# A change to a kernel

A Trainium2 kernel in raw Bass. Each change is traced through the code before it is run; then its result is given, and at the end why.

## The inputs

From the reference program:

~~~python
kernel_name = 'mk_gnn_resnorm_d2_gnn_r64_f3cad3'
~~~

The reference program's inputs, by name, type and shape:

~~~text
x: float32 [100000, 128]
src: int32 [50000]
dst: int32 [50000]
edge_weight: float32 [50000]
L0_gnn_W1: float32 [128, 128]
L0_gnn_b1: float32 [128]
L0_gnn_W2: float32 [128, 128]
L0_gnn_b2: float32 [128]
L0_gnn_g1: float32 [128]
L0_gnn_beta1: float32 [128]
L0_gnn_g2: float32 [128]
L0_gnn_beta2: float32 [128]
L1_gnn_factors: float32 [50000, 128]
L1_gnn_Wm: float32 [256, 128]
L1_gnn_bm: float32 [128]
L1_gnn_Wc: float32 [256, 128]
L1_gnn_bc: float32 [128]
~~~

## The kernel

This version passes the check below. Parts that the changes do not touch are left out, as marked.

~~~python
from contextlib import ExitStack
import concourse.bass as bass
from concourse import mybir
F32 = mybir.dt.float32
BF16 = mybir.dt.bfloat16
F16 = mybir.dt.float16
I32 = mybir.dt.int32
ALU = mybir.AluOpType
ACT = mybir.ActivationFunctionType
N = 100000
E = 50000
FACTORS = 50000
D = 128
SLOTS = 4
GROUP = 128 * SLOTS
EPS = 1e-5
NODE_FULL, NODE_TAIL = N // GROUP, (N % GROUP) // SLOTS
EDGE_FULL, EDGE_TAIL = E // GROUP, (E % GROUP) // SLOTS
NODE_GROUPS, EDGE_GROUPS = NODE_FULL + 1, EDGE_FULL + 1
DEG_COLS = NODE_GROUPS * SLOTS
ZERO_ROWS = -(-(N + GROUP) // EDGE_GROUPS)
# ... lines 22 to 24 left out
DMA = 16
def wait(eng, sem, value):
    if not isinstance(value, int) or value > 0:
        eng.wait_ge(sem, value)
def sweep(eng, full, tail, *stages, unroll=2):
    def position(turn, slot):
        for lag, step in stages:
            g = turn * unroll + slot - lag
            if not isinstance(g, int):
                step(g, turn + (slot - lag) // unroll, (slot - lag) % unroll, 128)
            elif 0 <= g <= full:
                step(g, g // unroll, g % unroll, tail if g == full else 128)
    first = 1 - -max(lag for lag, _ in stages) // unroll
    for g in range(first * unroll):
        position(g // unroll, g % unroll)
    with eng.Fori(first, full // unroll) as turn:
        for slot in range(unroll):
            position(turn, slot)
    for g in range(full // unroll * unroll, full + 1 + max(lag for lag, _ in stages)):
        position(g // unroll, g % unroll)
def wait_apart(eng, C, *waits):
    waits = [(sem, v) for sem, v in waits if not isinstance(v, int) or v > 0]
    for sem, value in waits:
        eng.wait_ge(sem, value)
    if waits:
        eng.sem_inc(C["passed"], 1)
class Chain:
    def __init__(self, eng, sem):
        self.eng, self.sem, self.base, self.n, self.per = eng, sem, 0, 0, None
    def start(self, group):
        self.base, self.n = group * (self.per or 0), 0
    def link(self, ins, apart=None):
        ins.then_inc(self.sem, 1)
        self.n += 1
        if apart is None:
            self.eng.wait_ge(self.sem, self.base + self.n)
        else:
            wait_apart(self.eng, apart, (self.sem, self.base + self.n))
    def end(self):
        self.per = self.per or self.n
        assert self.n == self.per, (self.n, self.per)
def zero_group(sums, group):
    rows = sums[bass.ds(group * ZERO_ROWS, ZERO_ROWS), :]
    return rows.rearrange("r c -> (r c)").rearrange("(p n) -> p n", p=128)
def row_groups(x, group, partitions):
    rows = x[bass.ds(group * GROUP, partitions * SLOTS), :]
# ... lines 71 to 73 left out
def build(nc, x, src, dst, w, W1, b1, W2, b2, g1, beta1, g2, beta2, factors, Wm, bm, Wc, bc, out):
    top = ExitStack()
    with top:
        C = {}
# ... lines 78 to 91 left out
        for ph, deep in (("d", 2), ("e1", 4), ("e2", 4), ("e3", 4)):
            C[f"{ph}_gathered"] = [top.enter_context(nc.semaphore(f"{ph}_gathered{q}")) for q in range(deep)]
            C[f"{ph}_scattered"] = last = top.enter_context(nc.semaphore(f"{ph}_scattered"))
# ... lines 95 to 122 left out
def setup(nc, C, W1, W2, Wm, Wc, bm, bc, vectors):
    with ExitStack() as ctx:
        loaded = ctx.enter_context(nc.semaphore("setup_loaded"))
# ... lines 126 to 128 left out
        def _(sp):
            n = 0
            for name, part in (("W1", W1), ("W2", W2), ("Wm_i", Wm[0:D, :]), ("Wm_j", Wm[D:2 * D, :]),
                               ("Wc_x", Wc[0:D, :]), ("Wc_a", Wc[D:2 * D, :])):
                sp.dma_start(C[name][:, :], part).then_inc(loaded, DMA)
                n += 1
            sp.dma_start(C["bc_rows"][:, :], bc.partition_broadcast(3)).then_inc(loaded, DMA)
            sp.dma_start(C["bm_rows"][:, :], bm.partition_broadcast(128)).then_inc(loaded, DMA)
            n += 2
            for i, v in enumerate(vectors):
                sp.dma_start(C["vectors"][:, i:i + 1], v.rearrange("(n o) -> n o", o=1)).then_inc(loaded, DMA)
                n += 1
            sp.wait_ge(loaded, DMA * n)
# ... lines 142 to 159 left out
def split_bc(nc, C):
    with ExitStack() as ctx:
        one = lambda name, dt=F32: ctx.enter_context(nc.sbuf_tensor(f"bc_{name}", [3, D], dt))
# ... lines 163 to 166 left out
        def _(dve):
            ch = Chain(dve, chain_sem)
# ... lines 169 to 187 left out
def degrees(nc, C, dst, w, sums, factors, from_factor):
    HALF = DEG_COLS // 2
    with ExitStack() as ctx:
        one = lambda name, shape, dt=F32: ctx.enter_context(nc.sbuf_tensor("d_" + name, shape, dt))
        sb = lambda name, shape, dt=F32: [one(f"{name}{q}", shape, dt) for q in range(2)]
        ps = lambda name: [ctx.enter_context(nc.psum_tensor(f"d_{name}{q}", [128, GROUP], F32)) for q in range(2)]
        sem = lambda name: ctx.enter_context(nc.semaphore("d_" + name))
# ... lines 195 to 201 left out
        parts = one("parts", [128, 3, SLOTS])
# ... lines 203 to 205 left out
        positive, root = one("positive", [128, DEG_COLS]), one("root", [128, DEG_COLS])
        deg, ps_facT, ps_part = ps("deg"), ps("ps_facT"), ps("ps_part")
        loaded = [sem(f"loaded{q}") for q in range(2)]
        gathered = C["d_gathered"]
        stored = [sem(f"stored{q}") for q in range(2)]
        chain_sem, hot_ready, hot_used = sem("chain"), sem("hot_ready"), sem("hot_used")
        zero_ready, zeroed, rooted, clamped = sem("zero_ready"), sem("zeroed"), sem("rooted"), sem("clamped")
        fac_ready, turned, turned_out, mixed, part_ready = (
            sem(n) for n in ("fac_ready", "turned", "turned_out", "mixed", "part_ready"))
        block = ctx.enter_context(nc.Block())
        @block.sync
        def _(sp):
            def load(g, turn, q, P):
                wait(sp, hot_ready, g - 1)
                sp.dma_start(ids[q][0:P, :], item_groups(dst, g, P)).then_inc(loaded[q], DMA)
                sp.dma_start(ws[q][0:P, :], item_groups(w, g, P)).then_inc(loaded[q], DMA)
                sp.dma_start(zero_group(sums, g), C["zero"][:, :]).then_inc(zeroed, DMA)
            def store(g, turn, q, P):
# ... lines 224 to 226 left out
            sp.wait_ge(zeroed, DMA * EDGE_GROUPS)
# ... lines 228 to 230 left out
        def _(pool):
            def gather(g, turn, q, P):
                wait_apart(pool, C, (fac_ready, g + 1), (turned, g - 1))
                for s in range(SLOTS):
                    pool.indirect_dma_start(out=fac[q][0:P, s, :], out_offset=None, in_=factors,
                                            in_offset=bass.IndirectOffsetOnAxis(ap=fac_id[q][0:P, s:s + 1], axis=0))\
                        .then_inc(gathered[q], DMA)
            sweep(pool, EDGE_FULL, EDGE_TAIL, (0, gather))
        @block.scalar
        def _(act):
            def copy(g, turn, q, P):
                act.wait_ge(turned, g + 1)
                wait(act, mixed, g - 1)
                nc.scalar.copy(facT[q][:, 0:P * SLOTS], ps_facT[q][:, 0:P * SLOTS]).then_inc(turned_out, 1)
            sweep(act, EDGE_FULL, EDGE_TAIL, (0, copy))
            act.wait_ge(clamped, 1)
            nc.scalar.activation(root[:, :], C["dinv"][:, :], ACT.Sqrt).then_inc(rooted, 1)
        @block.vector
        def _(dve):
            ch = Chain(dve, chain_sem)
            nc.vector.memset(zero_b[:, :], 0.0).then_inc(zero_ready, 1)
            def hot(g, turn, q, P):
                ch.start(g)
                wait(dve, hot_ready, g)
                dve.wait_ge(loaded[q], 2 * DMA * turn + 2 * DMA)
# ... lines 256 to 294 left out
            nc.vector.memset(root[:, 0:1], 0.0).then_inc(clamped, 1)
# ... lines 296 to 299 left out
        def _(pe):
# ... lines 301 to 312 left out
            def turn_fac(g, turn, q, P):
                pe.wait_ge(gathered[q], SLOTS * DMA * turn + SLOTS * DMA)
# ... lines 315 to 330 left out
def with_dinv(nc, C, x, table):
    DEEP = 4
    with ExitStack() as ctx:
        rows = [ctx.enter_context(nc.sbuf_tensor(f"s_rows{q}", [128, SLOTS, D + 1], F32)) for q in range(DEEP)]
        xin = [ctx.enter_context(nc.sbuf_tensor(f"s_x{q}", [128, SLOTS, D], F32)) for q in range(DEEP)]
        loaded = [ctx.enter_context(nc.semaphore(f"s_loaded{q}")) for q in range(DEEP)]
        stored = [ctx.enter_context(nc.semaphore(f"s_stored{q}")) for q in range(DEEP)]
        done = ctx.enter_context(nc.semaphore("s_done"))
# ... lines 339 to 341 left out
        def _(sp):
            def load(g, turn, q, P):
                wait(sp, copied, g - DEEP + 1)
                sp.dma_start(xin[q][0:P], row_groups(x, g, P)).then_inc(loaded[q], DMA)
            sweep(sp, NODE_FULL, NODE_TAIL, (0, load), unroll=DEEP)
        @block.scalar
        def _(act):
            def store(g, turn, q, P):
                act.wait_ge(done, g + 1)
                act.wait_ge(copied, g + 1)
                act.dma_start(row_groups(table, g, P), rows[q][0:P]).then_inc(stored[q], DMA)
            sweep(act, NODE_FULL, NODE_TAIL, (0, store), unroll=DEEP)
# ... lines 354 to 356 left out
        def _(dve):
            def fill(g, turn, q, P):
                wait_apart(dve, C, (stored[q], DMA * turn))
                nc.vector.tensor_copy(rows[q][0:P, :, D], C["dinv"][0:P, bass.ds(g * SLOTS, SLOTS)]).then_inc(done, 1)
                dve.wait_ge(loaded[q], DMA * turn + DMA)
                nc.vector.tensor_copy(rows[q][0:P, :, 0:D], xin[q][0:P]).then_inc(copied, 1)
            sweep(dve, NODE_FULL, NODE_TAIL, (0, fill), unroll=DEEP)
def edges(nc, C, ph, kind, src, dst, w, table, sums, next_sums, x_src, from_factor):
    cols = D if kind == 3 else D + 1
    key_of = src if kind == 3 else dst
    LOADS = 6 if kind == 3 else 4
    DEEP = 4
    with ExitStack() as ctx:
        one = lambda name, shape, dt=F32: ctx.enter_context(nc.sbuf_tensor(f"{ph}_{name}", shape, dt))
        sb = lambda name, shape, dt=F32: [one(f"{name}{q}", shape, dt) for q in range(DEEP)]
        ps = lambda name: [ctx.enter_context(nc.psum_tensor(f"{ph}_{name}{q}", [128, GROUP], F32)) for q in range(2)]
        sem = lambda name: ctx.enter_context(nc.semaphore(f"{ph}_{name}"))
        from_id, key = sb("from", [128, SLOTS], I32), sb("key", [128, SLOTS], I32)
        keys, wt = sb("keys", [128, GROUP], I32), sb("w", [128, SLOTS])
        rows = sb("rows", [128, SLOTS, cols])
        equal = sb("equal", [128, SLOTS, GROUP])
# ... lines 378 to 403 stand in the diff
            var_ready, sd_ready, rstd_ready, v_ready = (sem(n) for n in ("var_ready", "sd_ready", "rstd_ready", "v_ready"))
            turned, turned_out, mixed = sem("turned"), sem("turned_out"), sem("mixed")
        bn = C["bn_rows2"] if kind == 3 else C["bn_rows1"]
        block = ctx.enter_context(nc.Block())
        @block.sync
        def _(sp):
            def load(g, turn, q, P):
                W = P * SLOTS
                wait(sp, equal_ready, g - DEEP + 1)
                if kind == 3:
                    wait(sp, rows_used, g - DEEP + 1)
                    wait(sp, mixed, g - DEEP + 1)
                sp.dma_start(from_id[q][0:P, :], item_groups(src, g, P)).then_inc(loaded[q], DMA)
                sp.dma_start(key[q][0:P, :], item_groups(key_of, g, P)).then_inc(loaded[q], DMA)
                sp.dma_start(wt[q][0:P, :], item_groups(w, g, P)).then_inc(loaded[q], DMA)
                sp.dma_start(keys[q][0:P, 0:W], key_of[bass.ds(g * GROUP, W)].partition_broadcast(P))\
                    .then_inc(loaded[q], DMA)
                if kind == 3:
                    sp.dma_start(xs[q][0:P], row_groups(x_src, g, P)).then_inc(loaded[q], DMA)
                    sp.dma_start(ff[q][0:P], row_groups(from_factor, g, P)).then_inc(loaded[q], DMA)
                if kind != 3:
                    sp.dma_start(zero_group(next_sums, g), C["zero"][:, :]).then_inc(zeroed, DMA)
            def keep_x(g, turn, q, P):
                sp.wait_ge(gathered[q], SLOTS * DMA * turn + SLOTS * DMA)
                sp.dma_start(row_groups(x_src, g, P), rows[q][0:P, :, 0:D]).then_inc(kept[q], DMA)
            sweep(sp, EDGE_FULL, EDGE_TAIL, (0, load), *([(3, keep_x)] if kind == 1 else []), unroll=DEEP)
            if kind != 3:
                sp.wait_ge(zeroed, DMA * EDGE_GROUPS)
            if kind == 1:
# ... lines 433 to 435 left out
        def _(pool):
            def gather(g, turn, q, P):
                if kind == 1:
                    wait_apart(pool, C, (loaded[q], LOADS * DMA * turn + LOADS * DMA), (combined, g - DEEP + 1),
                               (kept[q], DMA * turn))
                else:
                    wait_apart(pool, C, (loaded[q], LOADS * DMA * turn + LOADS * DMA), (rows_used, g - DEEP + 1))
                for s in range(SLOTS):
                    pool.indirect_dma_start(out=rows[q][0:P, s, :], out_offset=None, in_=table,
                                            in_offset=bass.IndirectOffsetOnAxis(ap=from_id[q][0:P, s:s + 1], axis=0))\
                        .then_inc(gathered[q], DMA)
            def scatter(g, turn, q, P):
                wait_apart(pool, C, (sum_ready, g + 1), (added_at, g + 1), (scattered, DMA * SLOTS * g))
                for s in range(SLOTS):
                    pool.indirect_dma_start(out=sums, out_offset=bass.IndirectOffsetOnAxis(ap=add_at[q][0:P, s:s + 1], axis=0),
                                            in_=summed[q][0:P, s, :], in_offset=None, compute_op=ALU.add)\
                        .then_inc(scattered, DMA)
            sweep(pool, EDGE_FULL, EDGE_TAIL, (0, gather), (5 if kind == 3 else 2, scatter), unroll=DEEP)
# ... lines 454 to 528 stand in the diff
                pe.wait_ge(v_ready, g + 1)
                wait(pe, turned_out, g - 1)
                for s in range(SLOTS):
                    last = nc.tensor.transpose(ps_vT[q % 2][:, s * P:(s + 1) * P], v[q][0:P, s, :], C["ident"][0:P, 0:P])
                last.then_inc(turned, 1)
            def mix(g, turn, q, P):
                pe.wait_ge(turned_out, g + 1)
                wait(pe, msg_ready, g - 1)
                for s in range(SLOTS):
                    o = ps_msg[q % 2][0:P, s * D:(s + 1) * D]
# ... lines 539 to 541 left out
            def combine(g, turn, q, P):
                if kind == 1:
                    pe.wait_ge(gathered[q], SLOTS * DMA * turn + SLOTS * DMA)
                    m_rows = rows[q]
                elif kind == 2:
                    pe.wait_ge(rows_used, g + 1)
                    m_rows = msg[q]
                else:
                    pe.wait_ge(msg_ready, g + 1)
                    m_rows = msg[q]
                pe.wait_ge(equal_ready, g + 1)
                wait(pe, sum_ready, g - 1)
                for m in range(SLOTS):
                    for s in range(SLOTS):
                        last = nc.tensor.matmul(ps_sum[q % 2][0:P, m * D:(m + 1) * D],
                                                equal[q][0:P, s, m:P * SLOTS:SLOTS], m_rows[0:P, s, 0:D],
                                                start=(s == 0), stop=(s == SLOTS - 1))
                last.then_inc(combined, 1)
            sweep(pe, EDGE_FULL, EDGE_TAIL, *([(0, turn_v), (1, combine), (0, mix)] if kind == 3 else [(0, combine)]),
# ... lines 561 to 569 stand in the diff
                    last = nc.scalar.activation(v[q][0:P, s, :], y[q][0:P, s, :], ACT.Identity,
                                                bias=shift_n[q][0:P, s:s + 1], scale=rstd[q][0:P, s:s + 1])
                last.then_inc(v_ready, 1)
            def copy_v(g, turn, q, P):
                act.wait_ge(turned, g + 1)
                wait(act, mixed, g - DEEP + 1)
                nc.scalar.copy(vT[q][:, 0:P * SLOTS], ps_vT[q % 2][:, 0:P * SLOTS]).then_inc(turned_out, 1)
            def copy_msg(g, turn, q, P):
                act.wait_ge(mixed, g + 1)
                wait(act, combined, g - DEEP + 1)
                nc.scalar.activation(msg[q][0:P].rearrange("p s c -> p (s c)"), ps_msg[q % 2][0:P, :], ACT.Relu)\
                    .then_inc(msg_ready, 1)
            def copy_sum(g, turn, q, P):
# ... lines 583 to 589 stand in the diff
    in_cols, out_cols = (D, D + 1) if kind == 1 else (D + 1, D)
    W_in = C["W1"] if kind == 1 else C["W2"]
    with ExitStack() as ctx:
        one = lambda name, shape, dt=F32: ctx.enter_context(nc.sbuf_tensor(f"{ph}_{name}", shape, dt))
        sb = lambda name, shape, dt=F32: [one(f"{name}{q}", shape, dt) for q in range(DEEP)]
        ps = lambda name: [ctx.enter_context(nc.psum_tensor(f"{ph}_{name}{q}", [128, GROUP], F32)) for q in range(2)]
        sem = lambda name: ctx.enter_context(nc.semaphore(f"{ph}_{name}"))
        rows, sin = sb("rows", [128, SLOTS, in_cols]), sb("sin", [128, SLOTS, D])
        a, z, res = sb("a", [128, SLOTS, D]), sb("z", [128, SLOTS, D]), sb("res", [128, SLOTS, out_cols])
        zT, hT = sb("zT", [128, GROUP]), sb("hT", [128, GROUP])
        ps_zT, ps_hT, ps_h = ps("ps_zT"), ps("ps_hT"), ps("ps_h")
        loaded = [sem(f"loaded{q}") for q in range(DEEP)]
        stored = [sem(f"stored{q}") for q in range(DEEP)]
        a_chain, z_chain, a_ready, z_ready, stats_done = (
            sem(n) for n in ("a_chain", "z_chain", "a_ready", "z_ready", "stats_done"))
        z_turned, z_copied, mixed, h_copied, h_turned, res_ready, dinv_ready = (
            sem(n) for n in ("z_turned", "z_copied", "mixed", "h_copied", "h_turned", "res_ready", "dinv_ready"))
        block = ctx.enter_context(nc.Block())
        def dinv_of(g, P):
            return C["dinv"][0:P, bass.ds(g * SLOTS, SLOTS)].unsqueeze(2).to_broadcast([P, SLOTS, D])
        @block.sync
        def _(sp):
            def load(g, turn, q, P):
                wait(sp, a_ready, g - DEEP + 1)
                wait(sp, z_ready, g - DEEP + 1)
                sp.dma_start(rows[q][0:P], row_groups(table, g, P)).then_inc(loaded[q], DMA)
                sp.dma_start(sin[q][0:P], row_groups(sums, g, P)).then_inc(loaded[q], DMA)
            def store(g, turn, q, P):
                sp.wait_ge(res_ready, g + 1)
                sp.dma_start(row_groups(out, g, P), res[q][0:P]).then_inc(stored[q], DMA)
            sweep(sp, NODE_FULL, NODE_TAIL, (0, load), (6, store), unroll=DEEP)
# ... lines 621 to 623 left out
        def _(pool):
            ch = Chain(pool, a_chain)
            def first(g, turn, q, P):
                ch.start(g)
                pool.wait_ge(loaded[q], 2 * DMA * turn + 2 * DMA)
                wait(pool, z_ready, g - DEEP + 1)
                if kind == 1:
                    nc.gpsimd.tensor_tensor(a[q][0:P], rows[q][0:P], dinv_of(g, P), ALU.mult).then_inc(a_ready, 1)
                else:
                    ch.link(nc.gpsimd.tensor_tensor(a[q][0:P], rows[q][0:P, :, 0:D],
                                                    C["bn_rows1"][0:P, 0:1, :].to_broadcast([P, SLOTS, D]), ALU.mult))
                    nc.gpsimd.tensor_tensor(a[q][0:P], a[q][0:P],
                                            C["bn_rows1"][0:P, 1:2, :].to_broadcast([P, SLOTS, D]), ALU.add)\
                        .then_inc(a_ready, 1)
                ch.end()
            sweep(pool, NODE_FULL, NODE_TAIL, (0, first), unroll=DEEP)
        @block.vector
        def _(dve):
            ch = Chain(dve, z_chain)
            def to_z(g, turn, q, P):
                ch.start(g)
                dve.wait_ge(a_ready, g + 1)
                dve.wait_ge(loaded[q], 2 * DMA * turn + 2 * DMA)
# ... lines 647 to 652 left out
                nc.vector.tensor_tensor(z[q][0:P], z[q][0:P], dinv_of(g, P), ALU.mult).then_inc(z_ready, 1)
                ch.end()
            def stats(g, turn, q, P):
                dve.wait_ge(mixed, g + 1)
                nc.vector.bn_stats(C["stats"][:, bass.ds(g * 6, 6)], ps_hT[q % 2][:, 0:P * SLOTS]).then_inc(stats_done, 1)
                if kind == 1:
                    wait_apart(dve, C, (stored[q], DMA * turn))
                    nc.vector.tensor_copy(res[q][0:P, :, D], C["dinv"][0:P, bass.ds(g * SLOTS, SLOTS)])\
                        .then_inc(dinv_ready, 1)
            sweep(dve, NODE_FULL, NODE_TAIL, (0, to_z), (2, stats), unroll=DEEP)
        @block.tensor
        def _(pe):
# ... lines 665 to 683 left out
            sweep(pe, NODE_FULL, NODE_TAIL, (3, turn_h), (1, mix), (0, turn_z), unroll=DEEP)
        @block.scalar
        def _(act):
            def copy_h(g, turn, q, P):
# ... lines 688 to 690 left out
                nc.scalar.copy(hT[q][:, 0:P * SLOTS], ps_hT[q % 2][:, 0:P * SLOTS]).then_inc(h_copied, 1)
            def copy_z(g, turn, q, P):
                act.wait_ge(z_turned, g + 1)
                wait(act, mixed, g - DEEP + 1)
                nc.scalar.copy(zT[q][:, 0:P * SLOTS], ps_zT[q % 2][:, 0:P * SLOTS]).then_inc(z_copied, 1)
            def copy_rows(g, turn, q, P):
                act.wait_ge(h_turned, g + 1)
                if kind == 1:
                    act.wait_ge(dinv_ready, g + 1)
                wait(act, stored[q], DMA * turn)
                nc.scalar.copy(res[q][0:P, :, 0:D], ps_h[q % 2][0:P, :].rearrange("p (s c) -> p s c", c=D))\
# ... lines 702 to 708 stand in the diff
        sb = lambda name, shape, dt=F32: [one(f"{name}{q}", shape, dt) for q in range(DEEP)]
        ps = lambda name, banks=1: [ctx.enter_context(nc.psum_tensor(f"{ph}_{name}{q}", [128, banks, GROUP], F32))
                                    for q in range(2)]
        sem = lambda name: ctx.enter_context(nc.semaphore(f"{ph}_{name}"))
        rows, sin, xin = (sb(n, [128, SLOTS, D]) for n in ("rows", "sin", "xin"))
        a, y, v, h, y2, res = (sb(n, [128, SLOTS, D]) for n in ("a", "y", "v", "h", "y2", "res"))
        both = sb("both", [128, 2, GROUP])
        st, st2 = sb("st", [128, SLOTS, 6]), sb("st2", [128, SLOTS, 6])
        mv, mv2 = sb("mv", [128, SLOTS, 2]), sb("mv2", [128, SLOTS, 2])
        sd, rstd, off, sd2, rstd2, off2 = (sb(n, [128, SLOTS]) for n in ("sd", "rstd", "off", "sd2", "rstd2", "off2"))
# ... lines 719 to 726 stand in the diff
        block = ctx.enter_context(nc.Block())
        @block.sync
        def _(sp):
            def load(g, turn, q, P):
                wait(sp, y_ready, g - DEEP + 1)
                wait(sp, turned, g - DEEP + 1)
                sp.dma_start(rows[q][0:P], row_groups(table, g, P)).then_inc(loaded[q], DMA)
                sp.dma_start(sin[q][0:P], row_groups(sums, g, P)).then_inc(loaded[q], DMA)
                sp.dma_start(xin[q][0:P], row_groups(x, g, P)).then_inc(loaded[q], DMA)
            def store(g, turn, q, P):
# ... lines 737 to 743 stand in the diff
        def _(pool):
            ch = Chain(pool, pool_chain)
            def scale(g, turn, q, P):
                ch.start(g)
                pool.wait_ge(loaded[q], 3 * DMA * turn + 3 * DMA)
                wait(pool, y_ready, g - DEEP + 1)
                ch.link(nc.gpsimd.tensor_tensor(a[q][0:P], rows[q][0:P],
                                                C["bn_rows2"][0:P, 0:1, :].to_broadcast([P, SLOTS, D]), ALU.mult))
                nc.gpsimd.tensor_tensor(a[q][0:P], a[q][0:P],
                                        C["bn_rows2"][0:P, 1:2, :].to_broadcast([P, SLOTS, D]), ALU.add)\
                    .then_inc(a_ready, 1)
                ch.end()
            def norm_out(g, turn, q, P):
                wait_apart(pool, C, (norm2, g + 1), (stored[q], DMA * turn))
                for s in range(POOL_SLOTS):
# ... lines 759 to 813 stand in the diff
                pe.wait_ge(v_ready, g + 1)
                pe.wait_ge(loaded[q], 3 * DMA * turn + 3 * DMA)
                wait(pe, copied, g - 1)
                for s in range(SLOTS):
                    nc.tensor.transpose(ps_both[q % 2][:, 0, s * P:(s + 1) * P], v[q][0:P, s, :], C["ident"][0:P, 0:P])
                for s in range(SLOTS):
                    last = nc.tensor.transpose(ps_both[q % 2][:, 1, s * P:(s + 1) * P], sin[q][0:P, s, :], C["ident"][0:P, 0:P])
                last.then_inc(turned, 1)
            def mix(g, turn, q, P):
                pe.wait_ge(copied, g + 1)
# ... lines 824 to 831 left out
            sweep(pe, NODE_FULL, NODE_TAIL, (1, mix), (0, turn_both), unroll=DEEP)
        @block.scalar
        def _(act):
            def relu(g, turn, q, P):
                act.wait_ge(mixed, g + 1)
                wait(act, y2_ready, g - DEEP + 1)
                nc.scalar.activation(h[q][0:P].rearrange("p s c -> p (s c)"), ps_out[q % 2][0:P, 0, :], ACT.Relu)\
                    .then_inc(h_ready, 1)
            def root1(g, turn, q, P):
                act.wait_ge(var, g + 1)
                nc.scalar.activation(sd[q][0:P, :], mv[q][0:P, :, 1], ACT.Sqrt, bias=C["eps"][0:P, :]).then_inc(root, 1)
            def root_2(g, turn, q, P):
                act.wait_ge(var2, g + 1)
                nc.scalar.activation(sd2[q][0:P, :], mv2[q][0:P, :, 1], ACT.Sqrt, bias=C["eps"][0:P, :]).then_inc(root2, 1)
            def norm_v(g, turn, q, P):
                act.wait_ge(norm1, g + 1)
                wait(act, turned, g - DEEP + 1)
                wait(act, y2_ready, g - DEEP + 1)
                for s in range(SLOTS):
                    last = nc.scalar.activation(v[q][0:P, s, :], y[q][0:P, s, :], ACT.Identity,
                                                bias=off[q][0:P, s:s + 1], scale=rstd[q][0:P, s:s + 1])
                last.then_inc(v_ready, 1)
            def copy(g, turn, q, P):
                act.wait_ge(turned, g + 1)
                wait(act, mixed, g - DEEP + 1)
                nc.scalar.copy(both[q][:, :, 0:P * SLOTS], ps_both[q % 2][:, :, 0:P * SLOTS]).then_inc(copied, 1)
            def norm_rest(g, turn, q, P):
                act.wait_ge(norm2, g + 1)
                wait(act, stored[q], DMA * turn)
                for s in range(POOL_SLOTS, SLOTS):
# ... lines 862 to 869 stand in the diff
        mv = one("mv", [D, 2])
        sd = one("sd", [D, 1])
        ss = one("ss", [D, 2])
        mb = one("mb", [D, 1])
        wide = one("wide", [D, 2, 128])
        pr = ctx.enter_context(nc.psum_tensor(f"{ph}_ps", [128, 2 * D], F32))
        sem = lambda name: ctx.enter_context(nc.semaphore(f"{ph}_{name}"))
        chain_sem, var_ready, sd_ready, wide_ready, rows_ready = (sem(n) for n in ("chain", "var", "sd", "wide", "rows"))
        block = ctx.enter_context(nc.Block())
        b, gamma, beta = (C["vectors"][:, first + i:first + i + 1] for i in range(3))
        @block.vector
        def _(dve):
            ch = Chain(dve, chain_sem)
            ch.start(0)
            nc.vector.bn_aggr(mv[:, :], C["stats"][:, :]).then_inc(var_ready, 1)
            dve.wait_ge(sd_ready, 1)
            ch.link(nc.vector.reciprocal(sd[:, :], sd[:, :]))
            ch.link(nc.vector.tensor_tensor(mb[:, :], mv[:, 0:1], b, ALU.add))
            ch.link(nc.vector.tensor_tensor(ss[:, 0:1], gamma, sd[:, :], ALU.mult))
            ch.link(nc.vector.tensor_tensor(mb[:, :], b, mb[:, :], ALU.subtract))
            ch.link(nc.vector.tensor_tensor(mb[:, :], mb[:, :], ss[:, 0:1], ALU.mult))
            ch.link(nc.vector.tensor_tensor(ss[:, 1:2], mb[:, :], beta, ALU.add))
            nc.vector.tensor_copy(wide[:, :, :], ss[:, :].unsqueeze(2).to_broadcast([D, 2, 128])).then_inc(wide_ready, 1)
# ... lines 893 to 895 left out
        def _(act):
            act.wait_ge(var_ready, 1)
            nc.scalar.activation(sd[:, :], mv[:, 1:2], ACT.Sqrt, bias=C["eps"][:, :]).then_inc(sd_ready, 1)
# ... lines 899 to 922 left out
~~~

## The check

Each version is built for the chip and then run in the instruction-level simulator with its race detector on. The run must end, and the outputs must be finite and agree with the reference within bounds. A version can fail by a data race, a semaphore race, a deadlock, NaN or inf, wrong values, a read of memory that it has not written, or a refusal by the build. The simulator fills memory that was never written with NaN and refuses most reads of bytes that still belong to an earlier tile. The race detector takes semaphore waits and drains, with what follows from them, as order. Queue order serves between TensorE's matmuls and transposes, except in the row-tile case below; on another engine it does not order a compute instruction's write after an earlier compute instruction's read, whatever the distance. It also counts as data races, when nothing orders them, two engines on one PSUM bank and 32-partition quadrant, reads included; two matmuls from different row tiles of one tiling mode into one bank and quadrant; and two Pool instructions in which different Q7 cores both read or both write the same 16 partitions, the cores being counted from each operand's start partition. A wait on an engine's compute instruction covers its earlier compute instructions. Most reads of SBUF or PSUM bytes last written under another tensor's name are refused, padding included.

## Change 1, to the kernel above

~~~diff
--- before.py
+++ after.py
@@ -378,26 +378,27 @@
         add_at = sb("add_at", [128, SLOTS], I32)
         summed = sb("summed", [128, SLOTS, D])
         junk = one("junk", [128, SLOTS, GROUP], BF16)
-        key_f = sb("key_f", [128, SLOTS])
-        before, away, coef = (one(n, [128, SLOTS]) for n in ("before", "away", "coef"))
+        key_f, before, away, coef = (sb(n, [128, SLOTS]) for n in ("key_f", "before", "away", "coef"))
         ps_sum = ps("ps_sum")
         loaded = [sem(f"loaded{q}") for q in range(DEEP)]
         gathered, scattered = C[f"{ph}_gathered"], C[f"{ph}_scattered"]
-        place_chain, equal_chain, equal_ready, rows_used = (
-            sem(n) for n in ("place_chain", "equal_chain", "equal_ready", "rows_used"))
+        key_ready, before_ready, away_ready, equal_ready = (
+            sem(n) for n in ("key_ready", "before_ready", "away_ready", "equal_ready"))
         combined, sum_ready, added_at = sem("combined"), sem("sum_ready"), sem("added_at")
         if kind == 1:
             kept = [sem(f"kept{q}") for q in range(DEEP)]
         if kind != 3:
-            zeroed = sem("zeroed")
+            zeroed, coef_ready = sem("zeroed"), sem("coef_ready")
         if kind >= 2:
             msg = sb("msg", [128, SLOTS, D])
-            msg_ready, norm_chain = sem("msg_ready"), sem("norm_chain")
+            normed = msg
+            scaled, shifted, rows_used = sem("scaled"), sem("shifted"), sem("rows_used")
         if kind == 3:
             xs, ff = sb("xs", [128, SLOTS, D]), sb("ff", [128, SLOTS, D])
             y = sb("y", [128, SLOTS, D])
             st, mv = sb("st", [128, SLOTS, 6]), sb("mv", [128, SLOTS, 2])
-            scales_chain = sem("scales_chain")
+            normed, msg_ready = y, sem("msg_ready")
+            st_ready, inverse_ready = sem("st_ready"), sem("inverse_ready")
             sd, rstd, shift_n = sb("sd", [128, SLOTS]), sb("rstd", [128, SLOTS]), sb("shift_n", [128, SLOTS])
             v, vT = sb("v", [128, SLOTS, D]), sb("vT", [128, GROUP])
             ps_vT, ps_msg = ps("ps_vT"), ps("ps_msg")
@@ -454,75 +455,86 @@
             pool.wait_ge(scattered, DMA * SLOTS * EDGE_GROUPS)
         @block.vector
         def _(dve):
-            ch_place, ch_equal = Chain(dve, place_chain), Chain(dve, equal_chain)
-            def place(g, turn, q, P):
+            def float_key(g, turn, q, P):
+                dve.wait_ge(loaded[q], LOADS * DMA * turn + LOADS * DMA)
+                wait(dve, added_at, g - DEEP + 1)
+                wait(dve, equal_ready, g - DEEP + 1)
+                nc.vector.tensor_copy(key_f[q][0:P, :], key[q][0:P, :])
+                nc.vector.tensor_tensor(away[q][0:P, :], C["spare"][0:P, :], key[q][0:P, :], ALU.subtract)\
+                    .then_inc(key_ready, 1)
+            def count_before(g, turn, q, P):
                 W = P * SLOTS
-                ch_place.start(g)
-                wait(dve, added_at, g)
-                dve.wait_ge(loaded[q], LOADS * DMA * turn + LOADS * DMA)
-                nc.vector.tensor_copy(key_f[q][0:P, :], key[q][0:P, :])
-                ch_place.link(nc.vector.tensor_tensor(away[0:P, :], C["spare"][0:P, :], key[q][0:P, :], ALU.subtract))
+                dve.wait_ge(key_ready, g + 1)
+                wait(dve, before_ready, g)
                 for s in range(SLOTS):
                     last = nc.vector.scalar_tensor_tensor(junk[0:P, s, 0:W], keys[q][0:P, 0:W], key_f[q][0:P, s:s + 1],
                                                           C["earlier"][0:P, s, 0:W], ALU.is_equal, ALU.mult,
-                                                          accum_out=before[0:P, s:s + 1])
-                ch_place.link(last)
-                ch_place.link(nc.vector.scalar_tensor_tensor(away[0:P, :], before[0:P, :], 0.0, away[0:P, :], ALU.is_gt,
-                                                             ALU.mult))
+                                                          accum_out=before[q][0:P, s:s + 1])
+                last.then_inc(before_ready, 1)
+            def keep_away(g, turn, q, P):
+                dve.wait_ge(before_ready, g + 1)
+                nc.vector.scalar_tensor_tensor(away[q][0:P, :], before[q][0:P, :], 0.0, away[q][0:P, :], ALU.is_gt,
+                                               ALU.mult).then_inc(away_ready, 1)
+            def place(g, turn, q, P):
+                dve.wait_ge(away_ready, g + 1)
                 wait(dve, scattered, DMA * SLOTS * (g - DEEP + 1))
-                nc.vector.tensor_tensor(add_at[q][0:P, :], away[0:P, :], key[q][0:P, :], ALU.add).then_inc(added_at, 1)
-                ch_place.end()
+                nc.vector.tensor_tensor(add_at[q][0:P, :], away[q][0:P, :], key[q][0:P, :], ALU.add).then_inc(added_at, 1)
+            def coefficient(g, turn, q, P):
+                dve.wait_ge(gathered[q], SLOTS * DMA * turn + SLOTS * DMA)
+                wait(dve, equal_ready, g - DEEP + 1)
+                nc.vector.tensor_tensor(coef[q][0:P, :], wt[q][0:P, :], rows[q][0:P, :, D], ALU.mult)\
+                    .then_inc(coef_ready, 1)
             def equality(g, turn, q, P):
                 W = P * SLOTS
-                ch_equal.start(g)
+                dve.wait_ge(key_ready, g + 1)
                 if kind != 3:
-                    wait(dve, equal_ready, g)
-                    dve.wait_ge(gathered[q], SLOTS * DMA * turn + SLOTS * DMA)
-                    ch_equal.link(nc.vector.tensor_tensor(coef[0:P, :], wt[q][0:P, :], rows[q][0:P, :, D], ALU.mult))
+                    dve.wait_ge(coef_ready, g + 1)
                 wait(dve, combined, g - DEEP + 1)
                 for s in range(SLOTS):
                     last = nc.vector.tensor_scalar(equal[q][0:P, s, 0:W], keys[q][0:P, 0:W], key_f[q][0:P, s:s + 1],
-                                                   None if kind == 3 else coef[0:P, s:s + 1], ALU.is_equal,
+                                                   None if kind == 3 else coef[q][0:P, s:s + 1], ALU.is_equal,
                                                    *(() if kind == 3 else (ALU.mult,)))
                 last.then_inc(equal_ready, 1)
-                ch_equal.end()
-            if kind == 1:
-                sweep(dve, EDGE_FULL, EDGE_TAIL, (0, place), (0, equality), unroll=DEEP)
-                return
-            ch_norm = Chain(dve, norm_chain)
-            def norm(g, turn, q, P):
-                to = msg[q][0:P] if kind == 2 else y[q][0:P]
-                ch_norm.start(g)
+            def scale_rows(g, turn, q, P):
                 dve.wait_ge(gathered[q], SLOTS * DMA * turn + SLOTS * DMA)
                 wait(dve, combined if kind == 2 else v_ready, g - DEEP + 1)
-                ch_norm.link(nc.vector.tensor_tensor(to, rows[q][0:P, :, 0:D], bn[0:P, 0:1, :].to_broadcast([P, SLOTS, D]),
-                                                     ALU.mult))
-                ch_norm.link(nc.vector.tensor_tensor(to, to, bn[0:P, 1:2, :].to_broadcast([P, SLOTS, D]), ALU.add))
+                nc.vector.tensor_tensor(normed[q][0:P], rows[q][0:P, :, 0:D], bn[0:P, 0:1, :].to_broadcast([P, SLOTS, D]),
+                                        ALU.mult).then_inc(scaled, 1)
+            def shift_rows(g, turn, q, P):
+                dve.wait_ge(scaled, g + 1)
+                nc.vector.tensor_tensor(normed[q][0:P], normed[q][0:P], bn[0:P, 1:2, :].to_broadcast([P, SLOTS, D]),
+                                        ALU.add).then_inc(shifted, 1)
+            def relu_rows(g, turn, q, P):
+                dve.wait_ge(shifted, g + 1)
                 if kind == 2:
-                    nc.vector.tensor_scalar(to, to, 0.0, None, ALU.max).then_inc(rows_used, 1)
-                    ch_norm.end()
-                    return
-                nc.vector.scalar_tensor_tensor(to, to, 0.0, xs[q][0:P], ALU.max, ALU.add).then_inc(rows_used, 1)
+                    nc.vector.tensor_scalar(normed[q][0:P], normed[q][0:P], 0.0, None, ALU.max).then_inc(rows_used, 1)
+                else:
+                    nc.vector.scalar_tensor_tensor(y[q][0:P], y[q][0:P], 0.0, xs[q][0:P], ALU.max, ALU.add)\
+                        .then_inc(rows_used, 1)
+            def stats(g, turn, q, P):
                 dve.wait_ge(rows_used, g + 1)
                 for s in range(SLOTS):
                     last = nc.vector.bn_stats(st[q][0:P, s, :], y[q][0:P, s, :])
-                ch_norm.link(last, apart=C)
+                last.then_inc(st_ready, 1)
+            def variance(g, turn, q, P):
+                wait_apart(dve, C, (st_ready, g + 1))
                 for s in range(SLOTS):
                     last = nc.vector.bn_aggr(mv[q][0:P, s, :], st[q][0:P, s, :])
                 last.then_inc(var_ready, 1)
-                ch_norm.end()
-            if kind == 2:
-                sweep(dve, EDGE_FULL, EDGE_TAIL, (0, place), (0, equality), (0, norm), unroll=DEEP)
-                return
-            ch_scales = Chain(dve, scales_chain)
-            def scales(g, turn, q, P):
-                ch_scales.start(g)
+            def invert(g, turn, q, P):
                 dve.wait_ge(sd_ready, g + 1)
-                ch_scales.link(nc.vector.reciprocal(rstd[q][0:P, :], sd[q][0:P, :]))
+                nc.vector.reciprocal(rstd[q][0:P, :], sd[q][0:P, :]).then_inc(inverse_ready, 1)
+            def mean_shift(g, turn, q, P):
+                dve.wait_ge(inverse_ready, g + 1)
                 nc.vector.scalar_tensor_tensor(shift_n[q][0:P, :], mv[q][0:P, :, 0], -1.0, rstd[q][0:P, :], ALU.mult,
                                                ALU.mult).then_inc(rstd_ready, 1)
-                ch_scales.end()
-            sweep(dve, EDGE_FULL, EDGE_TAIL, (2, equality), (0, norm), (1, place), (0, scales), unroll=DEEP)
+            steps = {
+                1: [(0, float_key), (0, coefficient), (0, count_before), (0, equality), (0, keep_away), (0, place)],
+                2: [(0, float_key), (0, scale_rows), (0, count_before), (0, shift_rows), (0, keep_away), (0, coefficient),
+                    (0, relu_rows), (0, place), (0, equality)],
+                3: [(1, invert), (0, scale_rows), (1, mean_shift), (1, float_key), (0, shift_rows), (1, count_before),
+                    (0, relu_rows), (1, keep_away), (2, equality), (0, stats), (1, place), (0, variance)]}[kind]
+            sweep(dve, EDGE_FULL, EDGE_TAIL, *steps, unroll=DEEP)
         @block.tensor
         def _(pe):
             def turn_v(g, turn, q, P):
@@ -561,9 +573,10 @@
                   unroll=DEEP)
         @block.scalar
         def _(act):
-            def norm_v(g, turn, q, P):
+            def root(g, turn, q, P):
                 act.wait_ge(var_ready, g + 1)
                 nc.scalar.activation(sd[q][0:P, :], mv[q][0:P, :, 1], ACT.Sqrt, bias=C["eps"][0:P, :]).then_inc(sd_ready, 1)
+            def norm_v(g, turn, q, P):
                 act.wait_ge(rstd_ready, g + 1)
                 wait(act, turned, g - DEEP + 1)
                 for s in range(SLOTS):
@@ -583,7 +596,7 @@
                 act.wait_ge(combined, g + 1)
                 wait(act, scattered, DMA * SLOTS * (g - DEEP + 1))
                 nc.scalar.copy(summed[q][0:P].rearrange("p s c -> p (s c)"), ps_sum[q % 2][0:P, :]).then_inc(sum_ready, 1)
-            sweep(act, EDGE_FULL, EDGE_TAIL, *([(0, norm_v), (2, copy_sum), (1, copy_msg), (0, copy_v)] if kind == 3 else
+            sweep(act, EDGE_FULL, EDGE_TAIL, *([(0, root), (1, norm_v), (3, copy_sum), (2, copy_msg), (1, copy_v)] if kind == 3 else
                                                [(0, copy_sum)]), unroll=DEEP)
 def nodes(nc, C, ph, kind, x, table, sums, out):
     DEEP = 4
@@ -702,7 +715,7 @@
                     .then_inc(res_ready, 1)
             sweep(act, NODE_FULL, NODE_TAIL, (3, copy_rows), (2, copy_h), (0, copy_z), unroll=DEEP)
 def last_nodes(nc, C, x, table, sums, out):
-    ph, DEEP = "n3", 4
+    ph, DEEP = "n3", 6
     POOL_SLOTS = 3
     with ExitStack() as ctx:
         one = lambda name, shape, dt=F32: ctx.enter_context(nc.sbuf_tensor(f"{ph}_{name}", shape, dt))
@@ -719,8 +732,8 @@
         ps_both, ps_out = ps("ps_both", 2), ps("ps_out")
         loaded = [sem(f"loaded{q}") for q in range(DEEP)]
         stored = [sem(f"stored{q}") for q in range(DEEP)]
-        chain1, chain2, chain3, chain4, a_ready, y_ready, y2_ready = (
-            sem(n) for n in ("chain1", "chain2", "chain3", "chain4", "a_ready", "y_ready", "y2_ready"))
+        st_ready, st2_ready, inverse1, inverse2, a_ready, y_ready, y2_ready = (
+            sem(n) for n in ("st_ready", "st2_ready", "inverse1", "inverse2", "a_ready", "y_ready", "y2_ready"))
         var, root, norm1, var2, root2, norm2 = (sem(n) for n in ("var", "root", "norm1", "var2", "root2", "norm2"))
         v_ready, turned, copied, mixed, h_ready, res_pool, res_act, pool_chain = (
             sem(n) for n in ("v_ready", "turned", "copied", "mixed", "h_ready", "res_pool", "res_act", "pool_chain"))
@@ -737,7 +750,7 @@
                 sp.wait_ge(res_pool, g + 1)
                 sp.wait_ge(res_act, g + 1)
                 sp.dma_start(row_groups(out, g, P), res[q][0:P]).then_inc(stored[q], DMA)
-            sweep(sp, NODE_FULL, NODE_TAIL, (0, load), (9, store), unroll=DEEP)
+            sweep(sp, NODE_FULL, NODE_TAIL, (0, load), (10, store), unroll=DEEP)
             for q in range(DEEP):
                 sp.wait_ge(stored[q], DMA * len(range(q, NODE_GROUPS, DEEP)))
         @block.gpsimd
@@ -759,55 +772,51 @@
                     last = nc.gpsimd.tensor_scalar(res[q][0:P, s, :], y2[q][0:P, s, :], rstd2[q][0:P, s:s + 1],
                                                    off2[q][0:P, s:s + 1], ALU.mult, ALU.add)
                 last.then_inc(res_pool, 1)
-            sweep(pool, NODE_FULL, NODE_TAIL, (0, scale), (5, norm_out), unroll=DEEP)
+            sweep(pool, NODE_FULL, NODE_TAIL, (0, scale), (8, norm_out), unroll=DEEP)
         @block.vector
         def _(dve):
-            ch1, ch2, ch3, ch4 = (Chain(dve, c) for c in (chain1, chain2, chain3, chain4))
             def to_y(g, turn, q, P):
-                ch1.start(g)
                 dve.wait_ge(a_ready, g + 1)
                 dve.wait_ge(loaded[q], 3 * DMA * turn + 3 * DMA)
                 wait(dve, v_ready, g - DEEP + 1)
                 nc.vector.scalar_tensor_tensor(y[q][0:P], a[q][0:P], 0.0, xin[q][0:P], ALU.max, ALU.add)\
                     .then_inc(y_ready, 1)
-                dve.wait_ge(y_ready, g + 1)
-                for s in range(SLOTS):
-                    last = nc.vector.bn_stats(st[q][0:P, s, :], y[q][0:P, s, :])
-                ch1.link(last, apart=C)
-                for s in range(SLOTS):
-                    last = nc.vector.bn_aggr(mv[q][0:P, s, :], st[q][0:P, s, :])
-                last.then_inc(var, 1)
-                ch1.end()
             def to_y2(g, turn, q, P):
-                ch2.start(g)
                 dve.wait_ge(h_ready, g + 1)
                 wait(dve, res_pool, g - DEEP + 1)
                 wait(dve, res_act, g - DEEP + 1)
                 nc.vector.scalar_tensor_tensor(y2[q][0:P], v[q][0:P], 2.0, h[q][0:P], ALU.mult, ALU.add)\
                     .then_inc(y2_ready, 1)
-                dve.wait_ge(y2_ready, g + 1)
-                for s in range(SLOTS):
-                    last = nc.vector.bn_stats(st2[q][0:P, s, :], y2[q][0:P, s, :])
-                ch2.link(last, apart=C)
-                for s in range(SLOTS):
-                    last = nc.vector.bn_aggr(mv2[q][0:P, s, :], st2[q][0:P, s, :])
-                last.then_inc(var2, 1)
-                ch2.end()
-            def scales(g, turn, q, P):
-                ch3.start(g)
-                dve.wait_ge(root, g + 1)
-                ch3.link(nc.vector.reciprocal(rstd[q][0:P, :], sd[q][0:P, :]))
-                nc.vector.scalar_tensor_tensor(off[q][0:P, :], mv[q][0:P, :, 0], -1.0, rstd[q][0:P, :], ALU.mult,
-                                               ALU.mult).then_inc(norm1, 1)
-                ch3.end()
-            def scales2(g, turn, q, P):
-                ch4.start(g)
-                dve.wait_ge(root2, g + 1)
-                ch4.link(nc.vector.reciprocal(rstd2[q][0:P, :], sd2[q][0:P, :]))
-                nc.vector.scalar_tensor_tensor(off2[q][0:P, :], mv2[q][0:P, :, 0], -1.0, rstd2[q][0:P, :], ALU.mult,
-                                               ALU.mult).then_inc(norm2, 1)
-                ch4.end()
-            sweep(dve, NODE_FULL, NODE_TAIL, (5, scales2), (4, to_y2), (1, scales), (0, to_y), unroll=DEEP)
+            def stats_of(rows, ready, parts, done):
+                def stats(g, turn, q, P):
+                    dve.wait_ge(ready, g + 1)
+                    for s in range(SLOTS):
+                        last = nc.vector.bn_stats(parts[q][0:P, s, :], rows[q][0:P, s, :])
+                    last.then_inc(done, 1)
+                return stats
+            def variance_of(parts, ready, mean_var, done):
+                def variance(g, turn, q, P):
+                    wait_apart(dve, C, (ready, g + 1))
+                    for s in range(SLOTS):
+                        last = nc.vector.bn_aggr(mean_var[q][0:P, s, :], parts[q][0:P, s, :])
+                    last.then_inc(done, 1)
+                return variance
+            def inverse_of(deviation, ready, inverse, done):
+                def invert(g, turn, q, P):
+                    dve.wait_ge(ready, g + 1)
+                    nc.vector.reciprocal(inverse[q][0:P, :], deviation[q][0:P, :]).then_inc(done, 1)
+                return invert
+            def shift_of(mean_var, inverse, ready, shift, done):
+                def negate(g, turn, q, P):
+                    dve.wait_ge(ready, g + 1)
+                    nc.vector.scalar_tensor_tensor(shift[q][0:P, :], mean_var[q][0:P, :, 0], -1.0, inverse[q][0:P, :],
+                                                   ALU.mult, ALU.mult).then_inc(done, 1)
+                return negate
+            sweep(dve, NODE_FULL, NODE_TAIL, (0, to_y), (5, to_y2), (7, shift_of(mv2, rstd2, inverse2, off2, norm2)),
+                  (0, stats_of(y, y_ready, st, st_ready)), (0, variance_of(st, st_ready, mv, var)),
+                  (5, stats_of(y2, y2_ready, st2, st2_ready)), (5, variance_of(st2, st2_ready, mv2, var2)),
+                  (0, inverse_of(sd, root, rstd, inverse1)), (6, inverse_of(sd2, root2, rstd2, inverse2)),
+                  (1, shift_of(mv, rstd, inverse1, off, norm1)), unroll=DEEP)
         @block.tensor
         def _(pe):
             def turn_both(g, turn, q, P):
@@ -862,8 +871,8 @@
                     last = nc.scalar.activation(res[q][0:P, s, :], y2[q][0:P, s, :], ACT.Identity,
                                                 bias=off2[q][0:P, s:s + 1], scale=rstd2[q][0:P, s:s + 1])
                 last.then_inc(res_act, 1)
-            sweep(act, NODE_FULL, NODE_TAIL, (3, relu), (2, copy), (1, norm_v), (0, root1), (4, norm_rest),
-                  (3, root_2), unroll=DEEP)
+            sweep(act, NODE_FULL, NODE_TAIL, (5, relu), (6, root_2), (2, norm_v), (3, copy), (0, root1),
+                  (8, norm_rest), unroll=DEEP)
 def norm_rows(nc, C, ph, first, bn_rows):
     with ExitStack() as ctx:
         one = lambda name, shape: ctx.enter_context(nc.sbuf_tensor(f"{ph}_{name}", shape, F32))
~~~

### Trace

1. Hunks in order.
 - `edges` buffers: `before`, `away`, `coef` go from one copy to four. The chain semaphores are replaced by `key_ready`, `before_ready`, `away_ready`, `coef_ready`, `scaled`, `shifted`, `st_ready`, `inverse_ready`. `rows_used` now exists only for kind 2 and 3.
 - `edges` vector block: `place`, `equality`, `norm`, `scales` are split into short steps, ordered per kind in `steps`.
 - `edges` scalar block: `root` is split from `norm_v`. The kind 3 lags become 0, 1, 3, 2, 1.
 - `last_nodes`: `DEEP` 4 to 6, store lag 10, `norm_out` lag 8, vector work split into ten stages, scalar lags 5, 6, 2, 3, 0, 8.

2. Names and space. `rows_used` is read by `load` under `if kind == 3`, by `gather` in its else branch (kind 2 or 3), by `combine` for kind 2 and by `stats`, which only kind 3 runs, so its absence for kind 1 is harmless. `coef_ready` is made for kind != 3 and used only there. In `last_nodes` nine buffers of 2048 B by 6 give 110592 B, and `both` gives 4096 * 6 = 24576 B. The small ones are `st`, `st2` at 1152 B, `mv`, `mv2` at 384 B and six of 16 B at 576 B, for 137280 B in all. The growth is 45760 B and the printed parts of `C` are a few KiB each, far from the roughly 208 KiB usable. The `edges` growth is 144 B.

3. Kind 1, new vector order for each g, all lag 0: `float_key`, `coefficient`, `count_before`, `equality`, `keep_away`, `place`. RAW edges: `key_f` and `away` are covered by `key_ready` (g+1), whose increment sits on the second instruction and covers the first. `before` is covered by `before_ready`, `away` in place by `away_ready`, and `coef` by `coef_ready`. All of these close. `junk` has one copy, and `wait(dve, before_ready, g)` orders its writes across groups.

4. Reuse of the small slots, g=4 writing slot 0. `float_key(4)` waits `added_at` >= 1, which covers `keep_away(0)` and `place(0)` for `away` and `before`. It also waits `equal_ready` >= 1, which covers `count_before(0)` and `equality(0)` for `key_f`. `coef[0]` is covered by `equal_ready` >= 1. These close.

5. Reuse of the loaded slots: who reads `key[0]`, and what does `load(4)` wait for? Readers of group 0 are both `float_key(0)` instructions and `place(0)`, through `nc.vector.tensor_tensor(add_at[q][0:P, :], away[q][0:P, :], key[q][0:P, :], ALU.add)`. The overwrite is `sp.dma_start(key[q][0:P, :], item_groups(key_of, g, P))`, behind `wait(sp, equal_ready, g - DEEP + 1)`, which is `equal_ready` >= 1 at g=4. The other two waits in `load` are kind 3 only. In the old kind 1 sweep `(0, place), (0, equality)`, the `equal_ready` increment of a group came after that group's `place`, so it covered the read. Now the increment 1 comes from `equality(0)`, with `keep_away(0)` and `place(0)` still to be issued. A wait on `equality(0)` covers earlier vector instructions only.

6. Is `place(0)` ordered before `load(4)` by another path? SP also runs `keep_x` at lag 3, so before `load(4)` it has run `keep_x(0)` at position 3, waiting `gathered[0]` >= 64. Those gathers wait on Pool for `loaded[0]` only, since `combined` and `kept` are at 0 or below. Nothing there follows `place(0)`. The first Pool wait on `added_at` is `scatter(0)`, at position 2 after `gather(2)`. It comes after the group 0 gather, and SP at position 3 asks only for the group 0 gather. `keep_x(1)`, which asks for group 1's gather, stands after `load(4)`. Nor does SP wait on `scattered` or `added_at` inside `load`. No path exists.

7. A middle trip, g=40, slot 0. `load(40)` waits `equal_ready` >= 37, which is `equality(36)`. `keep_x(36)` at position 39 waits for `gather(36)`. Pool reached `gather(36)` after `scatter(33)`, which waited `added_at` >= 34, so `place(33)` is the latest one covered. `place(36)` reads `key[0]` and stays unordered with the DMA write of `load(40)`. The last, g=97, writes slot 1 with P = `EDGE_TAIL` = 84 (50000 - 97*512 = 336 edges). It waits `equal_ready` >= 94 and so has the same gap against `place(93)`. The Trainium skill's "Trainium Architecture — The Big Picture" calls engines independent processors kept apart only by semaphores, so timing gives no order here.

8. Other loaded buffers in kind 1. `keys` is read by `count_before` and `equality`, and `wt` by `coefficient`, none later than the `equal_ready` increment. `from_id[0]` is read by the group 0 gather, and `coefficient(0)` waits `gathered` before `equality(0)`. Only `key` is exposed.

9. Kind 2: `place` stands before `equality` at lag 0, so `equal_ready` covers it. `msg[q]` is rewritten after `combined` >= g-3, and `scaled`, `shifted`, `rows_used` order the in-place steps. Kind 3: `equality(g-4)` runs at position g-2 and `place(g-4)` at g-3, so the same load wait is sufficient. `rows_used` covers `xs` and `rows`. Those two kinds close where kind 1 does not.

10. Kind 3 progress. `invert(g)` at vector position g+1 needs `root(g)`, first in scalar position g, which needs `variance(g)` at vector position g. `equality(g-1)` at vector position g+1 needs `combined` >= g-4, long past. PE `combine(g-1)` at position g needs `msg_ready` from scalar position g+1 and `equal_ready` from vector position g+1; neither depends on PE work after that point. No cycle appears.

11. `last_nodes`. Vector position g ends by inverting `sd` of group g. Scalar `root1(g)` follows `relu(g-5)`, `root_2(g-6)`, `norm_v(g-2)` and `copy(g-3)`. These need `mixed` of g-5, `var2` from vector position g-1, `norm1` from vector position g-1 and `turned` of g-3, which needs `v_ready` from scalar position g-1. No cycle there. For reuse, `rstd[q]` is rewritten after `to_y(g)` waited `v_ready` >= g-5, covering `norm_v(g-6)`. `rstd2` and `mv2` follow `to_y2`'s `res_pool` and `res_act` waits. `st` follows the `root` wait, which covers the aggregation. These close; the left-out PE waits are not judged.

12. Weighing. The one fault met is in the e1 phase, ahead of kinds 2 and 3 and the last nodes: `place(g-4)` on VectorE reads `key[q]` while the DMA of `load(g)` writes it, with only `equality(g-4)` waited for. The missing order holds on every trip from g=4 and does not depend on schedule, so the race detector should report it before any output is compared. If the write landed early the scatter indices would also be wrong, but that is second. The forecast is a data race.

Verdict before the run: it fails with a data race (chance of passing: 5 in 100).

### Result

The version failed with a data race.

~~~text
RaceCondition: Single-core race (core 0)
WRITE(e1_key0) without proper synchronization with prior op READ(e1_key0) which is DVE instruction #3369, but this WRITE is only synchronized with DVE instructions through #3367. The current op is SDMA packets on HWDGE queue of SP (qSPDynamicHW) engines 0,1,2,3,4,5,6,7,8,9,10,11,12,13,14,15 (#624 on engine 0).
Prior Instruction I-2079 : DVE TensorTensor wait:S[e1_away_ready]>=1 out=[dt.int32@e1_add_at0_set:[[4, 128], [1, 4]]] in=[dt.float32@e1_away0_set:[[4, 128], [1, 4]], dt.int32@e1_key0_set:[[4, 128], [1, 4]]] op=AluOpType.add  update:S[e1_added_at]++1
Current Instruction I-1401 :  SP DMACopy out=[dt.int32@e1_key0_set:[[4, 128], [1, 4]]] in=[dt.int32@in_dst_set+2048:[[4, 128], [1, 4]]] queue=qSPDynamicHW mode=Copy oob_is_err=True cce_op=AluOpType.bypass single_packet=False ant_dge_precooked=True  update:S[e1_loaded0]+=16
~~~

## Trying a fix

Step 5 found it: DVE #3369 is `place(0)` reading `e1_key0`; #3367 is the last of the four `equality(0)` instructions, and the unsafe write is `load(4)`'s DMA. Moving kind 1's `equality` behind `place` makes the existing `equal_ready` wait cover it, as in kinds 2 and 3.

~~~diff
--- before.py
+++ after.py
@@ -530,5 +530,5 @@
                                                ALU.mult).then_inc(rstd_ready, 1)
             steps = {
-                1: [(0, float_key), (0, coefficient), (0, count_before), (0, equality), (0, keep_away), (0, place)],
+                1: [(0, float_key), (0, coefficient), (0, count_before), (0, keep_away), (0, place), (0, equality)],
                 2: [(0, float_key), (0, scale_rows), (0, count_before), (0, shift_rows), (0, keep_away), (0, coefficient),
                     (0, relu_rows), (0, place), (0, equality)],
~~~

The `equal_ready` increment of each group now follows its `place`, so `load(g)` is ordered behind the key read at every trip. No wait or buffer is added. `place(g)` can wait only for `scatter(g - 4)`, whose own `equality` is already issued, so no cycle appears. The remaining risk is a second fault in kind 3 or the ten-stage last nodes, where left-out PE waits matter. Chance of passing: 88 in 100.

The patched version passed the check.

The run confirms that the reorder closes the race in the simulator; the patched version was not run on a chip. It cures the fault without a new wait or buffer. It gives up `equality` ahead of `keep_away` and `place`, so `equality` now also stands behind `place`'s wait on `scattered`. A wait in `load` for `place`'s own increment would be another place. "can wait only for `scatter(g - 4)`" is false: `place` also has `dve.wait_ge(away_ready, g + 1)`.

## Why change 1 failed

The deciding rule is the check's: between two engines only waits and drains, with what follows from them, count as order, and a wait on an engine's compute instruction covers its earlier compute instructions, not later ones. Before the change the kind 1 sweep was `(0, place), (0, equality)`, which protected the read. A chip is exposed too (not run): the Trainium skill's architecture page has engines synchronize only through semaphores, and `keep_away` and `place` still have to run when the increment that `load` waits for arrives.

The trace in hindsight. The forecast was right, by the right cause. Steps 5 and 6 decided it.

Step 11 is false in "Vector position g ends by inverting `sd` of group g": the sweep follows that inversion with the `rstd2` inversion at lag 6 and ends with `shift_of(mv, rstd, ...)` at lag 1, for group g-1.

Step 7's "`place(33)` is the latest one covered" holds only for the path through Pool. The wait for `equality(36)` covers `place(35)` as well; `place(36)` stays uncovered, as the step says.

Step 2 leaned on the allocations of `C`, which are left out; the run got past the build. The pass of the patched version settles, for the simulator, progress in kind 3 and in `last_nodes`. The patch leaves `load` and the steps of kinds 2 and 3 as change 1 had them, so the pass also bears out step 9's claim that those two kinds close.

To carry over. When a vector chain is split and its steps reordered, list every reader of each loaded buffer and check that the waits before the reload, with what follows from them, cover each reader, for each kind's own order.
